# A change to a kernel

A Trainium2 kernel in raw Bass. Each change is traced through the code before it is run; then its result is given, and at the end why.

## The inputs

From the reference program:

~~~python
kernel_name = 'mk_prb_d2_jaxref_r4_2d0a06'
~~~

The reference program's inputs, by name, type and shape:

~~~text
L0_attn_seq_embeddings: float32 [8, 1024, 256]
L0_attn_in_proj_w: float32 [1024, 256]
L0_attn_conv_w: float32 [512, 1, 4]
L0_attn_conv_b: float32 [512]
L0_attn_x_proj_w: float32 [96, 512]
L0_attn_dt_proj_w: float32 [512, 64]
L0_attn_dt_proj_b: float32 [512]
L0_attn_A_log: float32 [512, 16]
L0_attn_D: float32 [512]
L0_attn_out_proj_w: float32 [256, 512]
L0_attn_ffn_w1: float32 [1024, 256]
L0_attn_ffn_b1: float32 [1024]
L0_attn_ffn_w2: float32 [256, 1024]
L0_attn_ffn_b2: float32 [256]
L0_ffn_scores: float32 [1024, 8]
L0_ffn_expert_weights: float32 [1024, 2]
L0_ffn_top_experts: int32 [1024, 2]
L0_ffn_w1: float32 [256, 2048]
L0_ffn_w2: float32 [2048, 256]
L1_attn_qkv_w: float32 [256, 768]
L1_attn_qkv_b: float32 [768]
L1_attn_w1_write: float32 [256, 64]
L1_attn_w2_write: float32 [256, 64]
L1_attn_w1_read: float32 [256, 64]
L1_attn_w2_read: float32 [256, 64]
L1_attn_memv_w: float32 [256, 256]
L1_attn_memv_b: float32 [256]
L1_attn_memg_w: float32 [256, 16]
L1_attn_memg_b: float32 [16]
L1_attn_mem_scale: float32 [16]
L1_attn_out_w: float32 [256, 256]
L1_attn_out_b: float32 [256]
L1_attn_J: float32 [6, 6]
L1_attn_decays: float32 [16]
L1_ffn_W1: float32 [1024, 256]
L1_ffn_b1: float32 [1024]
L1_ffn_W2: float32 [256, 1024]
L1_ffn_b2: float32 [256]
L1_ffn_scale: float32 []
~~~

## The kernel

This version passes the check below. Parts that the changes do not touch are left out, as marked.

~~~python
from contextlib import ExitStack
import concourse.bass as bass
from concourse import mybir
F32 = mybir.dt.float32
F32R = mybir.dt.float32r
BF16 = mybir.dt.bfloat16
ALU = mybir.AluOpType
ACT = mybir.ActivationFunctionType
AX_X = mybir.AxisListType.X
P = 128
B, S, D = 8, 1024, 256
NT = S // P
KD = D // P
HALF = 512
NC = S // HALF
TC = HALF // P
DI, NS, DTR, NCONV = 512, 16, 64, 4
MI = DI // P
FF = 1024
MF = FF // P
ME = 2048 // P
H, DH, NG = 16, 16, 8
# ... lines 23 to 26 left out
FCH = 3
# ... lines 28 to 46 left out
def ring_plan(units):
    plan, owner, count = {}, {}, {"a": 0, "v": 0}
    for n, (name, banks, drainers) in enumerate(units):
        need = {"a": 0, "v": 0}
        for bank in banks:
# ... lines 52 to 55 left out
        for bank in banks:
            owner[bank] = {who: count[who] for who in drainers}
        assert name not in plan
        plan[name] = (banks, n + 1, need, dict(owner[banks[0]]))
# ... lines 60 to 66 left out
    return out
def fill(c, n):
    if c == 0:
        return None
    if n < MF:
        return ("h", c - 1, n)
    if OUT_FROM <= n < OUT_FROM + TC:
# ... lines 74 to 99 stand in the diff
            names += [(("h", c, m), "a") for m in range(MF)]
            names += [(("o", c, t), "v") for t in range(TC)]
            names += [(("mu",), "v"), (("var",), "v")]
        out += narrow(names)
    return out
def layer1_names():
    out = [(("1",) + u, "a") for u in LN_UNITS]
    for t in range(NT):
        out += [(("pa", t), "av"), (("pb", t), "av")]
# ... lines 109 to 113 left out
    out += [(("qk", 0, i, c), "av") for i in range(2) for c in range(NC)]
# ... lines 115 to 143 left out
    plan, at = [], 0
    for u, (_, _, jt) in enumerate(EXPS):
# ... lines 146 to 159 left out
RING_COLS = 3 * S
EXPS_AT = exps_plan()
# ... lines 162 to 179 left out
ROW_PLAN = ring_plan(_units)
def lo_count(u, who):
    return sum(1 for e in EXPS[:u] if (e[2] in LO_POOL) == (who == "p"))
def build(nc, x_in, w_in, p_in, moe1_in, moe2_in, resid, out):
    ctx = ExitStack()
    with ctx:
        def sb(name, shape, dt=F32, where=ctx):
            return where.enter_context(nc.sbuf_tensor(name, shape, dt))
        def sem(name):
            return ctx.enter_context(nc.semaphore(name))
        w_all = sb("w_all", [P, W_COLS])
        mlp0_at = -(-nc.sbuf_base // 32) * 32
        sb("mlp0_place", [P, W_ALL_COLS - W_COLS + 8])
        p_all = sb("p_all", [P, P_COLS])
        x_row = sb("x_row", [P, NT, D])
        xT = sb("xT", [P, KD, S + 1])
# ... lines 196 to 202 stand in the diff
        ln_mv = sb("ln_mv", [P, NT, 2])
        ln_std = sb("ln_std", [P, NT])
        ln_rstd = sb("ln_rstd", [P, NT])
        row_stats = sb("row_stats", [P, NT, 6])
        row_mv = sb("row_mv", [P, 2])
        row_q = sb("row_q", [P, 8])
        def weight(name, k=None):
# ... lines 210 to 212 left out
        def param(name):
            a, b = P_AT[name]
            return p_all[:, a:b]
        ident = param("ident")
        arena_at = -(-nc.sbuf_base // 32) * 32
        arena_end = nc.sbuf_usable_end // 32 * 32
        sb("arena", [P, (arena_end - arena_at) // 4])
        def place(at, *buffers):
            views = []
            for name, shape, *dt in buffers:
                views.append(nc.alloc_sbuf_tensor_at(name, shape, dt[0] if dt else F32, offset=at))
                n = 4
                for extent in shape[1:]:
                    n *= extent
                at += -(-n // 32) * 32
            assert at <= arena_end, (at, arena_end)
            return views + [at]
        w_mlp0, = place(mlp0_at, ("w_mlp0", [P, W_ALL_COLS - W_COLS]))[:-1]
        k_odd, = place(mlp0_at, ("k_odd", [P, SLOTS, S], F32R))[:-1]
        w_up0 = w_mlp0[:, 0:KD * FF].rearrange("p (k n) -> p k n", k=KD)
        w_down0 = w_mlp0[:, KD * FF:].rearrange("p (k n) -> p k n", k=MF)
# ... lines 234 to 244 stand in the diff
            ("rden", [P, NT, 2]), ("seq", [P, NT, 2, DH]), ("smax", [P, NT, H]))
        vals_pad = vals[:, NT * H * VC:]
        vals_by_head = vals[:, 0:NT * H * VC].rearrange("p (t h s d) -> p t h s d", t=NT, h=H, s=2)
        even, odd, odd_hi = (rows[0:8, 0, :].bitcast(F32), rows[0:8, 1, 0:D].bitcast(F32),
                             rows[0:8, 1, D:2 * D].bitcast(F32))
        neg_hi, neg_lo = rows[32:34, 0, :], rows[32:34, 1, :]
        (xn1, pt1, pt2, outer, lines, norm, linesT, jlines, feat_w, feat_r, gsum, prod, gate_in, mem_in,
         gate8, _) = place(
# ... lines 253 to 258 left out
        qs, k_even, pt_at = place(body_at, ("qs", [P, SLOTS, S], F32R), ("k_even", [P, SLOTS, S], F32R))
        exps, exps_hi, *parts1, oT, _ = place(
            pt_at, ("exps", [P, RING_COLS]), ("exps_hi", [P, RING_COLS], F32R),
            *[(f"part1{i}", [P, S], F32R) for i in range(4)], ("oT", [P, S]))
        ks = [k_even, k_odd]
        exps_lo, _ = place(pt_at, ("exps_lo", [P, RING_COLS], F32R))
        *parts0, _ = place(pt_at, *[(f"part0{i}", [P, S], F32R) for i in range(4)])
        parts = [parts0, parts1]
        zT, g1, g2, h1, done, _ = place(
            body_at, ("zT", [P, KD, S]), ("g1", [P, KD, FF]), ("g2", [P, MF, D]), ("h1", [P, 3, HALF]),
# ... lines 269 to 274 stand in the diff
        params_in = sem("params_in")
        weights_in = sem("weights_in")
        mlp0_in = sem("mlp0_in")
        moe_in = sem("moe_in")
        setup_v = sem("setup_v")
        setup_a = sem("setup_a")
# ... lines 281 to 288 left out
        ring_filled = sem("ring_filled")
        drained_a = sem("drained_a")
        drained_v = sem("drained_v")
        ln_var = sem("ln_var")
        ln_sqrt = sem("ln_sqrt")
        xn_done = sem("xn_done")
        resid_in = sem("resid_in")
        resid_out = sem("resid_out")
        pad_zero = sem("pad_zero")
        tap_done = sem("tap_done")
# ... lines 299 to 306 stand in the diff
        skip_done = sem("skip_done")
        decay_done = sem("decay_done")
        driven = sem("driven")
        scanned = sem("scanned")
        weighed = sem("weighed")
        state_read = sem("state_read")
# ... lines 313 to 337 left out
        vals_done = sem("vals_done")
        oT_done = sem("oT_done")
        seq_done = sem("seq_done")
        z_done = sem("z_done")
        out_sum = sem("out_sum")
        out_left = sem("out_left")
        q_in = [sem(f"q_in{g}") for g in range(NG)]
        k_in = [sem(f"k_in{g}") for g in range(NG)]
        neg_in = [sem(f"neg_in{g}") for g in range(NG)]
# ... lines 347 to 359 stand in the diff
                nc.tensor.wait_ge(drained_a, need["a"])
            if need["v"]:
                nc.tensor.wait_ge(drained_v, need["v"])
            return ps[:, banks[0]:banks[-1] + 1, :].rearrange("p b n -> p (b n)")
        def full(eng, plan, unit):
            banks, ready, _, _ = plan[unit]
            eng.wait_ge(ring_filled, ready)
            return ps[:, banks[0]:banks[-1] + 1, :].rearrange("p b n -> p (b n)")
        def drained(eng, plan, unit, who):
            eng.wait_ge(drained_a if who == "a" else drained_v, plan[unit][3][who])
        chain = {"v": 0, "a": 0, "p": 0}
        def link(who, ins):
            chain[who] += 1
            signal = {"v": chain_v, "a": chain_a, "p": chain_p}[who]
            ins.then_inc(signal, 1)
            {"v": nc.vector, "a": nc.scalar, "p": nc.gpsimd}[who].wait_ge(signal, chain[who])
        def end_round(eng, n, leader=False):
            chain.update(v=0, a=0, p=0)
            eng.sem_inc(round_done, 1)
            if leader:
# ... lines 380 to 382 left out
                eng.sem_inc(round_go, 1)
            else:
                eng.wait_ge(round_go, n)
                eng.sem_inc(round_seen, 1)
        def wide(ap, middle):
            return ap.unsqueeze(1).broadcast_to([ap.shape[0], middle, ap.shape[1]])
# ... lines 389 to 402 left out
        def _(sp):
            sp.dma_start(p_all[:, :], p_in).then_inc(params_in, 16)
            sp.dma_start(x_row[:, :, :], x_in[0].rearrange("(t p) d -> p t d", p=P)).then_inc(x_loaded, 16)
            sp.dma_start(moe1[:, :, :], moe1_in).then_inc(moe_in, 16)
            sp.dma_start(moe2[:, :, :], moe2_in).then_inc(moe_in, 16)
            sp.dma_start(w_all[:, :], w_in[:, 0:W_COLS]).then_inc(weights_in, 16)
            sp.dma_start(w_mlp0[:, :], w_in[:, W_COLS:]).then_inc(weights_in, 16)
            sp.dma_start(resid[1:B], x_in[1:B]).then_inc(resid_out, 16)
            sp.dma_start(resid[B], x_in[0]).then_inc(resid_out, 16)
            sp.wait_ge(x_loaded, 16)
            sp.wait_ge(acc_read, 2 * NC)
            sp.dma_start(resid[0].rearrange("(t p) d -> p t d", p=P), x_row[:, :, :]).then_inc(resid_out, 16)
            sp.wait_ge(resid_out, 48)
            end_round(sp, 1, leader=True)
# ... lines 417 to 422 stand in the diff
                    sp.dma_start(even[r:r + 1, (r % 4) * D:(r % 4 + 1) * D], xn1[1 + 2 * r:2 + 2 * r, 0, :])\
                      .then_inc(rows_in, 16)
                sp.dma_start(odd, xn1[2:18:2, 0, :]).then_inc(rows_in, 16)
                sp.dma_start(odd_hi[4:8, :], xn1[10:18:2, 0, :]).then_inc(rows_in, 16)
                sp.wait_ge(k_odd_clear, 1)
                sp.wait_ge(stacks_clear, 1)
                def stack(g):
                    group = g // 4
                    q_hi, q_lo, k_hi, k_lo = parts[group]
                    for i in range(2):
                        for who in "av":
                            drained(sp, ROW_PLAN, ("qk", group, i, 1), who)
                    if g >= SLOTS:
                        full(sp, ROW_PLAN, ("st", 2 * (g - SLOTS) + 1, LAST_TILE))
                        for row in (48, 112):
                            sp.dma_start(qs[row:row + 2, g % SLOTS, :].bitcast(F32),
                                         k_odd[0:2, g % SLOTS, :].bitcast(F32)).then_inc(q_in[g], 16)
# ... lines 440 to 448 left out
                def maxima_rows(g):
                    for who in "av":
                        drained(sp, ROW_PLAN, ("mt", g), who)
                    for row, part in ((48, neg_hi), (49, neg_lo)):
                        sp.dma_start(qs[row:128:64, g % SLOTS, :].bitcast(F32), part.bitcast(F32))\
                          .then_inc(neg_in[g], 16)
# ... lines 455 to 464 left out
                sp.wait_ge(pt_read, H * NT)
                sp.dma_start(mix[:, :, :], resid[bass.ds(b + 1, 1), :, :].rearrange("a (t p) d -> p (a t) d", p=P))\
                  .then_inc(x_loaded, 16)
                for i in range(NT // 2):
                    sp.wait_ge(out_sum, i + 1)
                    sp.dma_start(
                        out[bass.ds(b, 1), 2 * i * P:(2 * i + 2) * P, :].rearrange("a (t p) d -> p (a t) d", p=P),
                        done[:, i, :, :]).then_inc(out_left, 16)
                    if i == 0:
                        sp.dma_start(w_mlp0[:, :], w_in[:, W_COLS:]).then_inc(mlp0_in, 16)
                sp.wait_ge(out_left, 16 * (NT // 2))
                sp.wait_ge(mlp0_in, 16)
                end_round(sp, b + 2, leader=True)
        @block.tensor
        def _(pe):
            mm, tp = nc.tensor.matmul, nc.tensor.transpose
            def normalised_T(plan, prefix, xn, base):
                for unit in LN_UNITS:
                    _, c, k = unit
# ... lines 484 to 488 left out
                    last.then_inc(ring_filled, 1)
            def mlp(plan, tag, c, n_hidden, up, src, down, hidden, base, fresh):
                for m in range(n_hidden + 1):
                    if m < n_hidden:
# ... lines 493 to 495 left out
                        last.then_inc(ring_filled, 1)
                    if m >= 1:
                        j = m - 1
                        drained(pe, plan, (tag, c, j), "a")
                        for tt in range(TC):
                            last = mm(acc_tile(tt), hidden[:, (base + j) % 3, tt * P:(tt + 1) * P], down[:, j, :],
                                      start=(fresh and j == 0 and tt % 2 == 0), stop=(j == n_hidden - 1),
                                      skip_group_check=True)
                        last.then_inc(h_read, 1)
            pe.wait_ge(params_in, 16)
            normalised_T(MOE_PLAN, (), mix, 0)
            pe.wait_ge(moe_in, 32)
            for c in range(NC):
                drained(pe, MOE_PLAN, ("xt", c, 1), "a")
                if c:
                    pe.wait_ge(acc_read, 2 * c)
# ... lines 512 to 518 stand in the diff
                plan = ROW_PLAN
                w = weight("in", KD)
                drained(pe, plan, ("xt", c, 1), "a")
                for m in range(MI):
                    bank = claim(plan, ("xm", c, m))
                    for k in range(KD):
                        last = mm(bank, w[:, k, m * P:(m + 1) * P], xT[:, k, tokens(TC * c, HALF)],
                                  start=(k == 0), stop=(k == KD - 1))
                    last.then_inc(ring_filled, 1)
                for t in range(TC):
                    bank = claim(plan, ("res", c, t))
                    for k in range(KD):
                        last = mm(bank, xT[:, k, tokens(TC * c + t)], w[:, k, DI:2 * DI],
                                  start=(k == 0), stop=(k == KD - 1))
                    last.then_inc(ring_filled, 1)
                w = weight("xproj", MI)
                bank = claim(plan, ("xd", c))
                for m in range(MI):
                    pe.wait_ge(silu_done, MI * c + m + 1)
                    last = mm(bank[0:DTR + 2 * NS, :], w[:, m, :], xm[:, m, :], start=(m == 0), stop=(m == MI - 1))
                last.then_inc(ring_filled, 1)
# ... lines 540 to 581 stand in the diff
                        if d == 0:
                            pe.wait_ge(y_gated, TC * c + t + 1)
                        last = tp(bank[:, t * P:(t + 1) * P], gate[:, t, d * P:(d + 1) * P], ident)
                    last.then_inc(ring_filled, 1)
                w = weight("oproj", MI)
                drained(pe, plan, ("yt", c, MI - 1), "a")
                for k in range(KD):
                    bank = claim(plan, ("m", c, k))
                    for d in range(MI):
                        last = mm(bank, w[:, d, k * P:(k + 1) * P], yT[:, d, :], start=(d == 0), stop=(d == MI - 1))
                    last.then_inc(ring_filled, 1)
                drained(pe, plan, ("m", c, KD - 1), "a")
                if c == NC - 1:
                    for m in range(MF):
# ... lines 596 to 598 left out
            def mlp0_up(c, m):
# ... lines 600 to 602 left out
                last.then_inc(ring_filled, 1)
            def mlp0_down(c, t):
# ... lines 605 to 612 left out
                last.then_inc(ring_filled, 1)
            def attention():
                plan = ROW_PLAN
                u = 0
                for e in EVENTS:
                    kind, h = e[0], e[1]
                    g = h // 2
                    if kind == "sm":
                        it = e[2]
                        both = claim(plan, e)
                        if it == 0 and h % 2 == 0:
                            pe.wait_ge(q_in[g], 96 if g < SLOTS else 128)
                            pe.wait_ge(k_in[g], 96)
                        width = (it + 1) * P
                        for at in range(0, width, HALF):
                            n = min(HALF, width - at)
                            mm(both[:, at:at + n], qs[:, g % SLOTS, it * P:(it + 1) * P],
                               ks[h % 2][:, g % SLOTS, at:at + n], start=True, stop=(at + n < width),
                               skip_group_check=True)
                        mm(both[:, it * P:width], ident_b[:, :], mask_b[:, 0, :], start=False, stop=True,
                           skip_group_check=True).then_inc(ring_filled, 1)
# ... lines 634 to 640 left out
                    elif kind == "st":
# ... lines 642 to 646 left out
                        for at in range(0, width, HALF):
                            n = min(HALF, width - at)
                            mm(both[:, at:at + n], ks[h % 2][:, g % SLOTS, jt * P:(jt + 1) * P],
                               qs[:, g % SLOTS, jt * P + at:jt * P + at + n], start=True, stop=(at > 0),
                               skip_group_check=True)
                        mm(both[:, 0:P], ident_b[:, :], mask_b[:, 1, :], start=False, stop=True,
                           skip_group_check=True).then_inc(ring_filled, 1)
                    elif kind == "pv":
# ... lines 655 to 660 left out
                        for part in (exps_hi, exps_lo):
# ... lines 662 to 666 left out
                            for at in (0, HALF):
# ... lines 668 to 670 left out
                                if lo < at + HALF:
                                    last = mm(pv_acc[:, lo:at + HALF], vals[:, first:first + VW],
# ... lines 673 to 675 left out
                                              skip_group_check=True)
# ... lines 677 to 686 left out
            def layer1():
# ... lines 688 to 690 left out
                for t in range(NT):
# ... lines 692 to 698 left out
                    for k in range(KD):
                        mm(bank[:, 0:D], xT[:, k, tokens(t)], tb[:, k, 0:D], start=(k == 0), stop=(k == KD - 1),
                           skip_group_check=True)
# ... lines 702 to 741 left out
                pick = param("sumpq").rearrange("p (c h) -> p c h", c=FCH)
# ... lines 743 to 763 left out
                for q in range(MF // 2):
# ... lines 765 to 768 left out
                    last.then_inc(ring_filled, 1)
                for c in range(NC):
                    if c:
                        pe.wait_ge(acc_read, 2 * c)
                    else:
                        drained(pe, plan, ("st", H - 1, LAST_TILE), "a")
                        drained(pe, plan, ("sm", H - 1, LAST_TILE), "v")
                    drained(pe, plan, ("zt", 1, c), "a")
                    for tt in range(TC):
                        for k in range(KD):
                            mm(acc_tile(tt), zT[:, k, (TC * c + tt) * P:(TC * c + tt + 1) * P],
                               weight("out", KD)[:, k, :], start=(tt % 2 == 0 and k == 0), stop=False,
                               skip_group_check=True)
                    drained(pe, plan, ("e2", MF // 2 - 1), "v")
                    mlp(plan, "g", c, MF, g1, [xT[:, k, tokens(TC * c, HALF)] for k in range(KD)], g2, h1,
                        MF * c, False)
            with pe.Fori(0, B) as b:
# ... lines 786 to 790 left out
                mm(bank[:, 0:1], param("mean"), row_mv[:, 0:1], start=True, stop=True).then_inc(ring_filled, 1)
                bank = claim(ROW_PLAN, ("var",))
                pe.wait_ge(row_sum, 2)
                mm(bank[:, 0:1], param("mean"), row_q[:, 1:2], start=True, stop=True).then_inc(ring_filled, 1)
# ... lines 795 to 797 left out
        def _(act):
            def f(out_, in_, func, **kw):
                return nc.scalar.activation(out_, in_, func, **kw)
# ... lines 801 to 803 left out
            def keep_xT(plan, prefix):
                for unit in LN_UNITS:
                    _, c, k = unit
                    bank = full(act, plan, prefix + unit)
                    f(xT[:, k, tokens(TC * c, HALF)], bank, ACT.Copy).then_inc(drained_a, 1)
            def hidden(plan, tag, c, n_hidden, func, bias, dst, base):
                for m in range(n_hidden):
                    bank = full(act, plan, (tag, c, m))
                    if base + m >= 3:
                        act.wait_ge(h_read, base + m - 2)
                    kw = {"bias": bias[:, m:m + 1]} if bias is not None else {}
                    f(dst[:, (base + m) % 3, :], bank, func, **kw).then_inc(drained_a, 1)
            act.wait_ge(params_in, 16)
# ... lines 817 to 831 stand in the diff
                if c:
                    act.wait_ge(conv_done, 3 * MI)
                    f(raw[:, :, 0:NCONV - 1], raw[:, :, HALF:HALF + NCONV - 1], ACT.Copy).then_inc(pad_zero, 1)
                act.wait_ge(pad_zero, c + 1)
                taps = param("convw").rearrange("p (m k) -> p m k", m=MI)
                for m in range(MI):
                    bank = full(act, plan, ("xm", c, m))
                    f(raw[:, m, NCONV - 1:], bank, ACT.Copy).then_inc(tap_done, 1)
                    f(xm[:, m, :], bank, ACT.Identity, scale=taps[:, m, NCONV - 1:NCONV],
                      bias=param("convb")[:, m:m + 1]).then_inc(drained_a, 1)
                for t in range(TC):
                    bank = full(act, plan, ("res", c, t))
                    if t == 0 and c:
                        drained(act, plan, ("yt", c - 1, MI - 1), "a")
                    f(gate[:, t, :], bank, ACT.Silu).then_inc(drained_a, 1)
                for m in range(MI):
# ... lines 848 to 876 stand in the diff
                        f(h0[:, m, :], full(act, plan, step), ACT.Identity, bias=param("fb1")[:, m:m + 1])\
                            .then_inc(drained_a, 1)
# ... lines 879 to 884 stand in the diff
                for k in range(KD):
                    bank = full(act, plan, ("m", c, k))
                    f(mT[:, k, :], bank, ACT.Copy).then_inc(drained_a, 1)
                if c == NC - 1:
                    for m in range(MF):
                        ins = f(h0[:, m, :], full(act, plan, ("h", c, m)), ACT.Gelu, bias=param("fb1")[:, m:m + 1])
                        ins.then_inc(drained_a, 1)
                    drained(act, plan, ("h", c, MF - 1), "a")
                    act.sem_inc(gelu_done, 1)
            def attention():
                plan = ROW_PLAN
                u = 0
                for e in EVENTS:
                    if e[0] == "mt":
                        g = e[1]
                        both = full(act, plan, e)
                        if g:
                            act.wait_ge(neg_in[g - 1], 32)
                        f(neg_hi, both[0:2, :], ACT.Copy, scale=-1.0).then_inc(drained_a, 1)
                    elif e[0] == "st":
                        h, jt = e[1], e[2]
                        both = full(act, plan, e)
                        if u == 0:
                            for slot in range(SLOTS):
                                act.wait_ge(q_in[slot], 96)
                                act.wait_ge(k_in[slot], 96)
# ... lines 911 to 913 left out
                        f(exps[:, at:at + width], both[:, 0:width], ACT.Exp,
                          scale=float(DH) ** -0.5).then_inc(drained_a, 1)
                        drained(act, plan, e, "a")
# ... lines 917 to 919 left out
            def layer1():
# ... lines 921 to 923 left out
                for t in range(NT):
                    bank = full(act, plan, ("pa", t))
                    f(pt1[:, t, 64:128], bank[:, D:D + 64], ACT.Copy).then_inc(tap_done, 1)
                    f(pt2[:, t, :], bank[:, D + 64:D + 192], ACT.Copy).then_inc(drained_a, 1)
                    bank = full(act, plan, ("pb", t))
                    f(pt1[:, t, 0:64], bank[:, D:D + 64], ACT.Copy).then_inc(drained_a, 1)
# ... lines 930 to 967 left out
        def _(dve):
            V = nc.vector
            def normalise(x, xn, n):
# ... lines 971 to 979 left out
                for t in range(NT):
                    V.tensor_scalar(xn[:, t, :], x[:, t, :], ln_mv[:, t, 0:1], ln_rstd[:, t:t + 1], ALU.subtract,
                                    ALU.mult).then_inc(xn_done, 1)
            V.memset(xT[:, :, 0:1], 0.0).then_inc(setup_v, 1)
            dve.wait_ge(params_in, 16)
            V.tensor_tensor(out_bias[:, :], param("outb"), param("gb2"), ALU.add).then_inc(setup_v, 1)
# ... lines 986 to 990 left out
            for c in range(NC):
                dve.wait_ge(h_read, ME * (c + 1))
                for tt in range(TC):
                    t = TC * c + tt
                    ins = V.scalar_tensor_tensor(x_row[:, t, :], acc_tile(tt), ew_sum[:, t:t + 1], x_row[:, t, :],
                                                 ALU.mult, ALU.add)
# ... lines 997 to 1000 left out
            def layer0(c):
                plan = ROW_PLAN
                taps = param("convw").rearrange("p (m k) -> p m k", m=MI)
                for k in range(NCONV - 1):
                    for m in range(MI):
                        step = 3 * MI * c + MI * k + m
                        if k == 0:
                            drained(dve, plan, ("xm", c, m), "a")
                        else:
                            dve.wait_ge(conv_done, step + 1 - MI)
# ... lines 1011 to 1020 stand in the diff
                    V.tensor_scalar(du[:, m, :], bank, bias[:, m:m + 1], CAP, ALU.add, ALU.min)\
                        .then_inc(dl_clamped, 1)
                for m in range(MI):
                    bank = full(dve, plan, ("dl", c, m))
                    dve.wait_ge(dl_log, MI * c + m + 1)
                    V.scalar_tensor_tensor(delta[:, m, :], bank, bias[:, m:m + 1], du[:, m, :], ALU.add, ALU.max)\
                        .then_inc(drained_v, 1)
# ... lines 1028 to 1054 stand in the diff
                    for t in range(TC):
                        mixed(c, t)
            def mixed(c, tt):
                t = TC * c + tt
                bank = full(dve, ROW_PLAN, ("o", c, tt))
                V.tensor_tensor(mix[:, t, :], bank[:, 0:D], param("fb2"), ALU.add).then_inc(drained_v, 1)
                drained(dve, ROW_PLAN, ("o", c, tt), "v")
                V.bn_stats(row_stats[:, t, :], mix[:, t, :]).then_inc(tile_mixed, 1)
            def finish_layer0():
                dve.wait_ge(tile_mixed, NT)
                V.bn_aggr(row_mv[:, :], row_stats[:, :, :].rearrange("p a b -> p (a b)")).then_inc(row_sum, 1)
                bank = full(dve, ROW_PLAN, ("mu",))
                dve.wait_ge(row_sum, 1)
                V.tensor_copy(row_q[:, 0:1], bank[:, 0:1]).then_inc(drained_v, 1)
                drained(dve, ROW_PLAN, ("mu",), "v")
                link("v", V.tensor_tensor(row_q[:, 4:5], row_mv[:, 0:1], row_q[:, 0:1], ALU.subtract))
# ... lines 1071 to 1073 left out
                V.tensor_scalar(row_q[:, 2:3], bank[:, 0:1], EPS, None, ALU.add).then_inc(drained_v, 1)
                drained(dve, ROW_PLAN, ("var",), "v")
                dve.sem_inc(ln_var, 1)
# ... lines 1077 to 1093 left out
            def keep_lo(g):
                for i, (hi, lo) in enumerate((parts[g][0:2], parts[g][2:4])):
                    for c in range(NC):
                        bank = full(dve, ROW_PLAN, ("qk", g, i, c))
                        drained(dve, ROW_PLAN, ("qk", g, i, c), "a")
                        half = slice(c * HALF, (c + 1) * HALF)
                        V.scalar_tensor_tensor(lo[:, half], bank, param("qkb")[:, 2 * i + g:2 * i + g + 1],
                                               hi[:, half].bitcast(F32), ALU.add, ALU.subtract)\
                            .then_inc(drained_v, 1)
# ... lines 1103 to 1157 left out
            def attention():
                plan = ROW_PLAN
                u = made = 0
                for e in EVENTS:
                    kind = e[0]
# ... lines 1163 to 1167 left out
                    elif kind == "lo":
                        if e[2] not in LO_POOL:
                            dve.wait_ge(exps_hi_done, made + 1)
                            at, width, _ = EXPS_AT[made]
# ... lines 1172 to 1190 left out
                    elif kind == "ot":
# ... lines 1192 to 1194 left out
                        V.tensor_tensor(seq[:, :, :, :], bank[:, :, :, 0:DH],
                                        rden[:, :, :].unsqueeze(3).broadcast_to([P, NT, 2, DH]), ALU.mult)\
                            .then_inc(drained_v, 1)
                        drained(dve, plan, e, "v")
                        part = z[:, :, g * 2 * DH:(g + 1) * 2 * DH]
                        last = V.tensor_tensor(part, part, seq[:, :, :, :].rearrange("p t h d -> p t (h d)"), ALU.add)
                last.then_inc(z_done, 1)
            def layer1():
# ... lines 1203 to 1207 left out
                scale = param("scale")
                w1, w2 = weight("g1", KD), weight("g2", MF)
                for k in range(KD):
                    for c in range(NC):
                        bank = full(dve, plan, ("e1", k, c))
                        half = slice(c * HALF, (c + 1) * HALF)
                        V.scalar_tensor_tensor(g1[:, k, half], bank, scale, w1[:, k, half], ALU.mult, ALU.add)\
                            .then_inc(drained_v, 1)
                for q in range(MF // 2):
                    bank = full(dve, plan, ("e2", q))
                    V.scalar_tensor_tensor(g2[:, 2 * q:2 * q + 2, :], bank.rearrange("p (k n) -> p k n", k=2), scale,
                                           w2[:, 2 * q:2 * q + 2, :], ALU.mult, ALU.add).then_inc(drained_v, 1)
# ... lines 1220 to 1223 left out
                for c in range(NC):
                    dve.wait_ge(h_read, MF * (c + 1))
                    for a in range(2):
                        i = 2 * c + a
                        V.tensor_tensor(done[:, i, :, :], ps[:, a, :].rearrange("p (t d) -> p t d", t=2),
                                        x_row[:, 2 * i:2 * i + 2, :], ALU.add).then_inc(out_sum, 1)
                        dve.wait_ge(out_sum, i + 1)
                        dve.sem_inc(acc_read, 1)
            with dve.Fori(0, B) as b:
                V.memset(raw[:, :, 0:NCONV - 1], 0.0).then_inc(pad_zero, 1)
                for c in range(NC):
                    layer0(c)
                finish_layer0()
                layer1()
                end_round(dve, b + 2)
        @block.gpsimd
        def _(pool):
            G = nc.gpsimd
# ... lines 1242 to 1263 stand in the diff
                link("p", G.memset(k_odd[0:64, :, :].bitcast(F32), 0.0))
                G.memset(k_odd[64:128, :, :].bitcast(F32), 1.0).then_inc(k_odd_clear, 1)
                pool.wait_ge(k_odd_clear, 1)
                G.memset(odd_hi, 0.0)
                G.memset(even, 0.0).then_inc(l1_clear, 1)
                G.memset(vals_by_head[:, :, :, 0, DH].bitcast(F32), 1.0)
                G.memset(vals_by_head[:, :, :, 1, DH].bitcast(F32), 0.0)
                G.memset(vals_pad.bitcast(F32), 0.0)
                for t in range(NT):
                    drained(pool, plan, ("pb", t), "a")
# ... lines 1274 to 1277 left out
                    G.tensor_tensor(outer[:, t % 2], a.unsqueeze(3).broadcast_to([P, 2 * H, 4, 4]),
# ... lines 1279 to 1282 left out
                G.tensor_copy(vals_by_head[:, :, :, 0, 0:DH], by_head).then_inc(vals_hi, 1)
                pool.wait_ge(vals_hi, 1)
                G.tensor_tensor(vals_by_head[:, :, :, 1, 0:DH], by_head,
                                vals_by_head[:, :, :, 0, 0:DH].bitcast(F32), ALU.subtract).then_inc(vals_done, 1)
                pool.wait_ge(vals_done, 1)
                pool.wait_ge(lines_done, 1)
                products(G, feat_r, lines[:, :, H:2 * H, :]).then_inc(feat_r_done, 1)
# ... lines 1290 to 1294 left out
                G.memset(k_even[32:64, :, :].bitcast(F32), 1.0).then_inc(stacks_clear, 1)
                pool.wait_ge(stacks_clear, 1)
                for u, (_, _, jt) in enumerate(EXPS):
                    if jt in LO_POOL:
                        pool.wait_ge(exps_hi_done, u + 1)
                        at, width, _ = EXPS_AT[u]
# ... lines 1301 to 1313 left out
def kernel(**inputs):
# ... lines 1315 to 1343 left out
    pick = np.zeros((P, 2 * NS), f32)
    for n in range(2 * NS):
        pick[n, n] = pick[2 * NS + n, n] = 1.0
# ... lines 1347 to 1383 left out
~~~

## The check

Each version is built for the chip and then run in the instruction-level simulator with its race detector on. The run must end, and the outputs must be finite and agree with the reference within bounds. A version can fail by a data race, a semaphore race, a deadlock, NaN or inf, wrong values, a read of memory that it has not written, or a refusal by the build. The simulator fills memory that was never written with NaN and refuses most reads of bytes that still belong to an earlier tile. The race detector takes semaphore waits and drains, with what follows from them, as order. Queue order serves between TensorE's matmuls and transposes, except in the row-tile case below; on another engine it does not order a compute instruction's write after an earlier compute instruction's read, whatever the distance. It also counts as data races, when nothing orders them, two engines on one PSUM bank and 32-partition quadrant, reads included; two matmuls from different row tiles of one tiling mode into one bank and quadrant; and two Pool instructions in which different Q7 cores both read or both write the same 16 partitions, the cores being counted from each operand's start partition. A wait on an engine's compute instruction covers its earlier compute instructions. Most reads of SBUF or PSUM bytes last written under another tensor's name are refused, padding included.

## Change 1, to the kernel above

~~~diff
--- before.py
+++ after.py
@@ -74,26 +74,25 @@
         return ("o", c - 1, n - OUT_FROM)
     return None
 OUT_FROM = MF + 2
+BC_SLOTS = 3
+DBU_SLOTS = 2
+DECAY_BANKS = (4, 5, 6)
+W_SLOTS = 6
+def step_of(c, n, d):
+    return (c * NS + n) * MI + d
+def piece_of(c, u, d):
+    return (c * (NS + 1) + u) * MI + d
 def layer0_units():
     out = narrow([(u, "a") for u in LN_UNITS])
-    def b_unit(c, n):
-        return (("B", c, n), [4], "a")
-    def c_unit(c, n):
-        return (("C", c, n), [5 + n % 2], "v")
     for c in range(NC):
         names = [(("xm", c, m), "a") for m in range(MI)]
         names += [(("res", c, t), "a") for t in range(TC)]
-        names += [(("xd", c), "v")]
+        names += [(("xd", c), "av")]
         names += [(("dl", c, m), "v") for m in range(MI)]
         out += narrow(names)
-        out += [b_unit(c, 0), c_unit(c, 0), b_unit(c, 1), c_unit(c, 1)]
         for n in range(NS):
-            if n + 2 < NS:
-                out += [b_unit(c, n + 2)]
             if fill(c, n):
                 out += [(fill(c, n), [7], "a" if n < MF else "v")]
-            if n + 2 < NS:
-                out += [c_unit(c, n + 2)]
         names = [(("yt", c, m), "a") for m in range(MI)]
         names += [(("m", c, k), "a") for k in range(KD)]
         if c == NC - 1:
@@ -196,7 +195,6 @@
         neg_a = sb("neg_a", [P, MI * NS])
         ident_b = sb("ident_b", [P, P], BF16)
         mask_b = sb("mask_b", [P, 2, P], BF16)
-        pick_r = sb("pick_r", [2 * 2 * NS, 2 * NS], F32R)
         out_bias = sb("out_bias", [P, D])
         ew_sum = sb("ew_sum", [P, NT])
         ln_stats = sb("ln_stats", [P, NT, 6])
@@ -234,11 +232,12 @@
         _, moe1, moe2, moe_h, _ = place(
             arena_at, ("mix_place", [P, NT, D]), ("moe1", [P, KD, ME * P]), ("moe2", [P, ME, D]),
             ("moe_h", [P, 3, HALF]))
-        (mix, raw, xm, delta, du, gate, dt_low, bc_parts, b_wide, decay, state, carry, mT, h0, _) = place(
+        (mix, raw, xm, delta, du, gate, dt_low, bc_rows, bc_wide, drive, heavy, carry, mT, h0, _) = place(
             arena_at, ("mix", [P, NT, D]), ("raw", [P, MI, NCONV - 1 + HALF]), ("xm", [P, MI, HALF]),
             ("delta", [P, MI, HALF]), ("du", [P, MI, HALF]), ("gate", [P, TC, DI]), ("dt_low", [DTR, HALF]),
-            ("bc_parts", [4 * NS, HALF], F32R), ("b_wide", [P, 3, HALF]), ("decay", [P, 2, MI, HALF]),
-            ("state", [P, 3, MI, HALF]), ("carry", [P, NS, MI]), ("mT", [P, KD, HALF]), ("h0", [P, MF, HALF]))
+            ("bc_rows", [2 * NS, HALF]), ("bc_wide", [P, BC_SLOTS, 2, HALF]), ("drive", [P, DBU_SLOTS, MI, HALF]),
+            ("heavy", [P, W_SLOTS, HALF]), ("carry", [P, NS, MI]), ("mT", [P, KD, HALF]), ("h0", [P, MF, HALF]))
+        bc_dram = nc.dram_tensor("bc_dram", (NC, NS, 2, HALF), F32, kind="Internal").ap()
         yT = xm
         (vals, z, rows, rden, seq, smax, body_at) = place(
             arena_at, ("vals", [P, NT * H * VC + VW], F32R), ("z", [P, NT, D]), ("rows", [P, 2, S], F32R),
@@ -269,6 +268,8 @@
             ("done", [P, NT // 2, 2, D]))
         ps = ctx.enter_context(nc.psum_tensor("ps", [P, 8, 512], F32))
         y_acc = ps[:, 0:4, :]
+        def state_bank(k):
+            return ps[:, DECAY_BANKS[k % len(DECAY_BANKS)], :]
         pv_acc = ps[0:VW, 2:4, :].rearrange("p b n -> p (b n)")
         def acc_tile(tt):
             return ps[:, tt // 2, (tt % 2) * D:(tt % 2 + 1) * D]
@@ -299,8 +300,9 @@
         conv_done = sem("conv_done")
         silu_done = sem("silu_done")
         gate_done = sem("gate_done")
-        bc_hi = sem("bc_hi")
-        dt_done = sem("dt_done")
+        bc_saved = sem("bc_saved")
+        bc_in = [sem(f"bc_in{i}") for i in range(BC_SLOTS)]
+        carried = sem("carried")
         dl_clamped = sem("dl_clamped")
         dl_log = sem("dl_log")
         du_done = sem("du_done")
@@ -347,13 +349,13 @@
         per_round = [
             x_loaded, mlp0_in, chain_v, chain_a, chain_p, ring_filled, drained_a,
             drained_v, ln_var, ln_sqrt, xn_done, resid_in, pad_zero,
-            tap_done, conv_done, silu_done, gate_done, bc_hi, dt_done,
+            tap_done, conv_done, silu_done, gate_done, bc_saved, carried,
             dl_clamped, dl_log, du_done, skip_done, decay_done, driven,
             scanned, weighed, state_read, y_gated, gelu_done, tile_mixed, h_read, acc_read,
             row_sum, l1_clear, rows_in, outer_done, lines_read, lines_sq,
             lines_sqrt, gates_read, lines_done, feat_w_done, feat_r_done, sig_done, k_odd_clear, stacks_clear,
             pt_read, exps_hi_done, exps_lo_v, exps_lo_p, v_summed, vals_hi,
-            vals_done, oT_done, seq_done, z_done, out_sum, out_left] + q_in + k_in + neg_in
+            vals_done, oT_done, seq_done, z_done, out_sum, out_left] + q_in + k_in + neg_in + bc_in
         def claim(plan, unit):
             banks, _, need, _ = plan[unit]
             if need["a"]:
@@ -417,6 +419,18 @@
             with sp.Fori(0, B) as b:
                 sp.dma_start(x_row[:, :, :], resid[bass.ds(b, 1), :, :].rearrange("a (t p) d -> p (a t) d", p=P))\
                   .then_inc(resid_in, 16)
+                for c in range(NC):
+                    drained(sp, ROW_PLAN, ("xd", c), "a")
+                    sp.dma_start(bc_dram[c].rearrange("n w t -> w n t"), bc_rows[:, :]).then_inc(bc_saved, 16)
+                    sp.wait_ge(bc_saved, 16 * (c + 1))
+                    for n in range(NS):
+                        j = c * NS + n
+                        if j >= BC_SLOTS:
+                            sp.wait_ge(driven, j - BC_SLOTS + 1)
+                            sp.wait_ge(weighed, MI * (j - BC_SLOTS + 1))
+                        sp.dma_start(bc_wide[:, j % BC_SLOTS, :, :],
+                                     bc_dram[c, n:n + 1].broadcast_to([P, 2, HALF]))\
+                          .then_inc(bc_in[j % BC_SLOTS], 16)
                 sp.wait_ge(xn_done, 1)
                 sp.wait_ge(l1_clear, 1)
                 for r in range(8):
@@ -512,7 +526,7 @@
                 mlp(MOE_PLAN, "h", c, ME, moe1, [xT[:, k, tokens(TC * c, HALF)] for k in range(KD)], moe2, moe_h,
                     ME * c, True)
             pe.wait_ge(weights_in, 32)
-            pe.wait_ge(setup_a, 6)
+            pe.wait_ge(setup_a, 5)
             pe.wait_ge(setup_v, 3)
             end_round(pe, 1)
             def layer0(c):
@@ -540,42 +554,32 @@
                 w = weight("dt")
                 for m in range(MI):
                     bank = claim(plan, ("dl", c, m))
-                    pe.wait_ge(dt_done, c + 1)
+                    if m == 0:
+                        drained(pe, plan, ("xd", c), "v")
                     mm(bank, w[0:DTR, m * P:(m + 1) * P], dt_low[:, :], start=True, stop=True)\
                         .then_inc(ring_filled, 1)
-                def spread(name, n):
-                    bank = claim(plan, (name, c, n))
-                    col = n if name == "B" else NS + n
-                    mm(bank, pick_r[:, col:col + 1].broadcast_to([4 * NS, P]), bc_parts[:, :],
-                       start=True, stop=True).then_inc(ring_filled, 1)
-                def add_y(u):
-                    for d in range(MI):
-                        for t in range(TC):
-                            last = mm(y_acc[:, t, d * P:(d + 1) * P],
-                                      state[:, (c * (NS + 1) + u) % 3, d, t * P:(t + 1) * P], ident,
-                                      is_transpose=True, start=(u == 0 and d == 0), stop=(u == NS),
-                                      skip_group_check=True)
+                def add_y(u, d):
+                    slot = piece_of(c, u, d) % W_SLOTS
+                    for t in range(TC):
+                        last = mm(y_acc[:, t, d * P:(d + 1) * P], heavy[:, slot, t * P:(t + 1) * P], ident,
+                                  is_transpose=True, start=(u == 0 and d == 0), stop=(u == NS),
+                                  skip_group_check=True)
                     last.then_inc(state_read, 1)
-                drained(pe, plan, ("xd", c), "v")
-                for n in range(2):
-                    spread("B", n)
-                    spread("C", n)
                 if c:
                     pe.wait_ge(y_gated, TC * c)
-                pe.wait_ge(skip_done, c + 1)
-                add_y(0)
+                for d in range(MI):
+                    pe.wait_ge(skip_done, MI * c + d + 1)
+                    add_y(0, d)
                 for n in range(NS):
-                    if n + 2 < NS:
-                        spread("B", n + 2)
                     step = fill(c, n)
                     if step and step[0] == "h":
                         mlp0_up(*step[1:])
                     elif step:
                         mlp0_down(*step[1:])
-                    pe.wait_ge(weighed, c * NS + n + 1)
-                    if n + 2 < NS:
-                        spread("C", n + 2)
-                    add_y(n + 1)
+                    for d in range(MI):
+                        pe.wait_ge(weighed, step_of(c, n, d) + 1)
+                        add_y(n + 1, d)
+                pe.wait_ge(carried, NS * MI)
                 for d in range(MI):
                     bank = claim(plan, ("yt", c, d))
                     for t in range(TC):
@@ -817,15 +821,14 @@
             f(ident_b[:, :], ident, ACT.Copy).then_inc(setup_a, 1)
             f(mask_b[:, 0, :], param("mask"), ACT.Copy).then_inc(setup_a, 1)
             f(mask_b[:, 1, :], param("maskt"), ACT.Copy).then_inc(setup_a, 1)
-            f(pick_r[:, :], param("pick")[0:4 * NS, :], ACT.Copy).then_inc(setup_a, 1)
             f(neg_a[:, :], param("alog"), ACT.Exp).then_inc(setup_a, 1)
-            act.wait_ge(setup_a, 5)
+            act.wait_ge(setup_a, 4)
             f(neg_a[:, :], neg_a[:, :], ACT.Copy, scale=-1.0).then_inc(setup_a, 1)
             deviation(1)
             keep_xT(MOE_PLAN, ())
             for c in range(NC):
                 hidden(MOE_PLAN, "h", c, ME, ACT.Gelu_apprx_tanh, None, moe_h, ME * c)
-            act.wait_ge(setup_a, 6)
+            act.wait_ge(setup_a, 5)
             end_round(act, 1)
             def layer0(c):
                 plan = ROW_PLAN
@@ -848,29 +851,31 @@
                     act.wait_ge(conv_done, 3 * MI * c + 2 * MI + m + 1)
                     f(xm[:, m, :], xm[:, m, :], ACT.Silu).then_inc(silu_done, 1)
                 bank = full(act, plan, ("xd", c))
-                f(bc_parts[0:2 * NS, :], bank[DTR:DTR + 2 * NS, :], ACT.Copy).then_inc(bc_hi, 1)
+                if c:
+                    act.wait_ge(bc_saved, 16 * c)
+                f(bc_rows[:, :], bank[DTR:DTR + 2 * NS, :], ACT.Copy).then_inc(drained_a, 1)
                 for m in range(MI):
                     act.wait_ge(dl_clamped, MI * c + m + 1)
                     link("a", f(du[:, m, :], du[:, m, :], ACT.Exp))
                 for m in range(MI):
                     f(du[:, m, :], du[:, m, :], ACT.Ln, bias=1.0).then_inc(dl_log, 1)
-                def b_wide_copy(n):
-                    j = c * NS + n
-                    bank = full(act, plan, ("B", c, n))
-                    if j >= 3:
-                        act.wait_ge(driven, j - 2)
-                    f(b_wide[:, j % 3, :], bank, ACT.Copy).then_inc(drained_a, 1)
-                b_wide_copy(0)
+                def keep_carry(k):
+                    act.wait_ge(weighed, k + 1)
+                    f(carry[:, k // MI, k % MI:k % MI + 1], state_bank(k)[:, HALF - 1:HALF], ACT.Copy)\
+                        .then_inc(carried, 1)
+                banks = len(DECAY_BANKS)
                 drained(act, plan, ("dl", c, MI - 1), "v")
                 for n in range(NS):
-                    j = c * NS + n
-                    if j >= 2:
-                        act.wait_ge(scanned, MI * (j - 1))
                     for d in range(MI):
-                        f(decay[:, j % 2, d, :], delta[:, d, :], ACT.Exp,
-                          scale=neg_a[:, d * NS + n:d * NS + n + 1]).then_inc(decay_done, 1)
-                    if n + 1 < NS:
-                        b_wide_copy(n + 1)
+                        k = step_of(c, n, d)
+                        if k >= banks:
+                            if c == 0:
+                                keep_carry(k - banks)
+                                act.wait_ge(carried, k - banks + 1)
+                            else:
+                                act.wait_ge(weighed, k - banks + 1)
+                        f(state_bank(k), delta[:, d, :], ACT.Exp, scale=neg_a[:, d * NS + n:d * NS + n + 1])\
+                            .then_inc(decay_done, 1)
                     step = fill(c, n - 1) if n else None
                     if step and step[0] == "h":
                         m = step[2]
@@ -879,6 +884,9 @@
                     if c and n == MF:
                         drained(act, plan, ("h", c - 1, MF - 1), "a")
                         f(h0[:, :, :], h0[:, :, :], ACT.Gelu).then_inc(gelu_done, 1)
+                if c == 0:
+                    for k in range(step_of(1, 0, 0) - banks, step_of(1, 0, 0)):
+                        keep_carry(k)
                 for d in range(MI):
                     bank = full(act, plan, ("yt", c, d))
                     f(yT[:, d, :], bank, ACT.Copy).then_inc(drained_a, 1)
@@ -1011,10 +1019,7 @@
                         V.scalar_tensor_tensor(xm[:, m, :], raw[:, m, k:k + HALF], taps[:, m, k:k + 1], xm[:, m, :],
                                                ALU.mult, ALU.add).then_inc(conv_done, 1)
                 bank = full(dve, plan, ("xd", c))
-                dve.wait_ge(bc_hi, c + 1)
-                V.tensor_copy(dt_low[:, :], bank[0:DTR, :]).then_inc(dt_done, 1)
-                V.tensor_tensor(bc_parts[2 * NS:4 * NS, :], bank[DTR:DTR + 2 * NS, :],
-                                bc_parts[0:2 * NS, :].bitcast(F32), ALU.subtract).then_inc(drained_v, 1)
+                V.tensor_copy(dt_low[:, :], bank[0:DTR, :]).then_inc(drained_v, 1)
                 bias = param("dtb")
                 for m in range(MI):
                     bank = full(dve, plan, ("dl", c, m))
@@ -1028,27 +1033,33 @@
                 for m in range(MI):
                     drained(dve, plan, ("dl", c, m), "v")
                     V.tensor_tensor(du[:, m, :], delta[:, m, :], xm[:, m, :], ALU.mult).then_inc(du_done, 1)
+                def weigh(k):
+                    j, d = k // MI, k % MI
+                    piece = piece_of(c, j - c * NS + 1, d)
+                    dve.wait_ge(scanned, k + 1)
+                    dve.wait_ge(bc_in[j % BC_SLOTS], 16 * (j // BC_SLOTS + 1))
+                    if piece >= W_SLOTS:
+                        dve.wait_ge(state_read, piece - W_SLOTS + 1)
+                    V.tensor_tensor(heavy[:, piece % W_SLOTS, :], bc_wide[:, j % BC_SLOTS, 1, :], state_bank(k),
+                                    ALU.mult).then_inc(weighed, 1)
+                if c:
+                    dve.wait_ge(carried, NS * MI)
                 for n in range(NS):
                     j = c * NS + n
-                    slot = (c * (NS + 1) + n + 1) % 3
                     dve.wait_ge(driven, j + 1)
                     for d in range(MI):
-                        dve.wait_ge(decay_done, MI * j + d + 1)
-                        V.tensor_tensor_scan(state[:, slot, d, :], decay[:, j % 2, d, :], state[:, slot, d, :],
+                        k = step_of(c, n, d)
+                        dve.wait_ge(decay_done, k + 1)
+                        V.tensor_tensor_scan(state_bank(k), state_bank(k), drive[:, j % DBU_SLOTS, d, :],
                                              carry[:, n, d:d + 1] if c else 0.0, ALU.mult, ALU.add)\
                             .then_inc(scanned, 1)
-                    dve.wait_ge(scanned, MI * (j + 1))
-                    if c == 0:
-                        link("v", V.tensor_copy(carry[:, n, :], state[:, slot, :, HALF - 1]))
-                    bank = full(dve, plan, ("C", c, n))
-                    V.tensor_tensor(state[:, slot, :, :], state[:, slot, :, :], wide(bank, MI), ALU.mult)\
-                        .then_inc(weighed, 1)
-                    dve.wait_ge(weighed, j + 1)
-                    dve.sem_inc(drained_v, 1)
+                        if n or d:
+                            weigh(k - 1)
                     step = fill(c, n - 1) if n else None
                     if step and step[0] == "o":
                         mixed(*step[1:])
-                dve.wait_ge(state_read, (c + 1) * (NS + 1))
+                weigh(step_of(c, NS - 1, MI - 1))
+                dve.wait_ge(state_read, piece_of(c + 1, 0, 0))
                 for t in range(TC):
                     V.tensor_tensor(gate[:, t, :], y_acc[:, t, :], gate[:, t, :], ALU.mult).then_inc(y_gated, 1)
                 if c == NC - 1:
@@ -1242,22 +1253,21 @@
             end_round(pool, 1)
             def layer0(c):
                 plan = ROW_PLAN
-                w = c * (NS + 1)
-                pool.wait_ge(silu_done, MI * (c + 1))
-                if c:
-                    pool.wait_ge(state_read, w - 2)
                 for d in range(MI):
-                    last = G.tensor_scalar(state[:, w % 3, d, :], xm[:, d, :], param("dskip")[:, d:d + 1], None,
-                                           ALU.mult)
-                last.then_inc(skip_done, 1)
+                    piece = piece_of(c, 0, d)
+                    pool.wait_ge(silu_done, MI * c + d + 1)
+                    if piece >= W_SLOTS:
+                        pool.wait_ge(state_read, piece - W_SLOTS + 1)
+                    G.tensor_scalar(heavy[:, piece % W_SLOTS, :], xm[:, d, :], param("dskip")[:, d:d + 1], None,
+                                    ALU.mult).then_inc(skip_done, 1)
                 pool.wait_ge(du_done, MI * (c + 1))
                 for n in range(NS):
-                    j, w = c * NS + n, c * (NS + 1) + n + 1
-                    drained(pool, plan, ("B", c, n), "a")
-                    if w >= 3:
-                        pool.wait_ge(state_read, w - 2)
-                    G.tensor_tensor(state[:, w % 3, :, :], du[:, :, :], wide(b_wide[:, j % 3, :], MI), ALU.mult)\
-                        .then_inc(driven, 1)
+                    j = c * NS + n
+                    pool.wait_ge(bc_in[j % BC_SLOTS], 16 * (j // BC_SLOTS + 1))
+                    if j >= DBU_SLOTS:
+                        pool.wait_ge(scanned, MI * (j - DBU_SLOTS + 1))
+                    G.tensor_tensor(drive[:, j % DBU_SLOTS, :, :], du[:, :, :],
+                                    wide(bc_wide[:, j % BC_SLOTS, 0, :], MI), ALU.mult).then_inc(driven, 1)
             def layer1():
                 plan = ROW_PLAN
                 pool.wait_ge(xn_done, 1)
~~~

### Trace

1. Hunks in order.
 - Constants: `BC_SLOTS` 3, `DBU_SLOTS` 2, three banks 4, 5, 6, `W_SLOTS` 6. The B and C ring units go, and `xd` becomes "av".
 - `pick_r` goes. `bc_parts`, `b_wide`, `decay`, `state` become `bc_rows`, `bc_wide`, `drive`, `heavy` plus the DRAM tensor `bc_dram`.
 - `state_bank(k)` is added. Semaphores `bc_hi`, `dt_done` become `bc_saved`, `carried`, `bc_in[3]`, all in `per_round`.
 - SP saves and broadcasts the rows. `setup_a` targets fall by one.
 - PE drops the spreads and reads `heavy` piece by piece.
 - ACT writes decay into PSUM and copies carries. DVE scans in place in PSUM and weighs into `heavy`. Pool writes skip pieces and `drive`.

2. Space. Old four buffers per partition: 2048 + 6144 + 16384 + 24576 = 49152 bytes. New: 2048 + 12288 + 16384 + 12288 = 43008. The arena use shrinks and only `carry`, `mT`, `h0` move down 6144 bytes. Layer 1 overlays them only after `finish_layer0`, which waits `tile_mixed` NT, so PE has finished reading `h0` and `mT`. Every new name is rewritten each round before it is read.

3. Setup counts. Three copies plus the Exp make 4, matching `act.wait_ge(setup_a, 4)`. The scaling copy makes 5, matching both later waits.

4. Do ACT and DVE collide on the `xd` bank now that `bc_hi` is gone? ACT reads `bank[DTR:DTR + 2 * NS, :]`, partitions 64–95, quadrant 2. DVE reads `bank[0:DTR, :]`, partitions 0–63, quadrants 0 and 1. The Trainium skill's page "PSUM — Partial Sum Buffer" states that different quadrants of one bank may be accessed together. DVE's former read of 64–95 is removed, so they are disjoint. PE's next claim of that bank takes both counts through "av", a form `qk` already uses. `dt_low` is guarded by `drained(pe, plan, ("xd", c), "v")`, and its c=1 rewrite follows `full` of xd(1), later in PE's order than the old dl matmuls.

5. The DRAM round trip. SP waits `xd` drained by ACT, so `bc_rows` is written. Row w*16+n goes to `bc_dram[c][n][w]`; w=0 is B and w=1 is C, matching old columns n and NS+n. The reads follow `sp.wait_ge(bc_saved, 16 * (c + 1))`, as the DMA page requires of a dependent DMA. For c=1 ACT waits `bc_saved` 16 before rewriting `bc_rows`; the second save is issued only after that rewrite, so no other increment meets the wait. Is the operand form legal? The destination is [2,16,512] and the source [32,512]: equal count 16384, source partitions in dim 0, row-major order equal. Whether the builder insists on equal shapes is not printed; this remains a risk. The broadcast read is [128,2,512] on both sides, and a source may repeat.

6. `bc_wide` slots. j=3, slot 0: SP waits `driven` 1 and `weighed` 4, so both readers of j=0 are done. j=16, slot 1: waits 14 and 56, readers of j=13 done. j=31: waits 29 and 116. Consumers wait 16*(j//3+1): j=3 needs 32. The next increment of that semaphore comes only after both consumers passed their waits, so it has one DMA in flight.

7. First PSUM use of banks 4–6. Could a ring unit still be there? ACT waits `drained(act, plan, ("dl", c, MI - 1), "v")`. DVE drains are in order, so all four dl units are read. The body of `narrow` is left out, so its bank list is unseen; `y_acc` holds 0–3 and fills use 7, and four dl units over four banks would cover 4–6. PE's claims chain back ACT's own reads of earlier units.

8. Bank rotation, c=0. k=0,1,2 write banks 4,5,6. k=3: `keep_carry(0)` waits `weighed` 1, copies column 511 of bank 4, waits `carried` 1, then writes bank 4. DVE meanwhile has scan(1), scan(2), weigh(1) on banks 5 and 6. k=63: keep 60, `carried` 61, bank 4. The tail loop keeps 61, 62, 63, giving 64. For c=1, k=64: waits `weighed` 62, and the prior ring chain covers the rest; k=67 waits 65; k=127 waits 125. DVE's scan(k) after its own weigh(k-3) read is ordered through `weighed`, ACT and `decay_done`. No two engines share a bank.

9. Return of banks to PE. For c=0 `pe.wait_ge(carried, NS * MI)` covers ACT's last reads, and `weighed` 64 covers DVE. For c=1 `carried` is already 64, but no carry reads remain; `weighed` 128 covers all. DVE's c=1 scans read `carry` after `dve.wait_ge(carried, NS * MI)`. The next round's overwrite is behind the barrier.

10. `heavy` slots. Pool writes pieces 0–3; k=0 is piece 4, k=1 piece 5, k=2 piece 6 in slot 0 with `state_read` 1. k=63 is piece 67, wait 62. c=1 skip: piece 68, slot 2, wait 63, so piece 62 is read. k=64: u=1, piece 72, slot 0, wait 67, piece 66 read. PE increments once per piece in that order, total 68 per half, matching `piece_of(c + 1, 0, 0)`. Writes by Pool and DVE to a slot are joined through PE's read.

11. `drive` and `du`. j=2 waits `scanned` 4, j=31 waits 120; correct for two slots. DVE rewrites `du` in c=1 after waiting `driven` 16. `delta` is rewritten after `decay_done` 64 was awaited. `xm`'s Pool reads precede `yT` through `skip_done`, PE, DVE and yt.

12. Operands. The scan takes one PSUM input, SBUF `drive` and a SBUF or immediate start; weigh takes one PSUM and one SBUF input. The VectorE limit of one PSUM tensor input holds. Output is fp32. Pool touches SBUF only. PE transposes fp32, with each y bank started once at u=0, d=0.

13. Is there a cycle? DVE order is scan(k), weigh(k-1). scan(3) needs decay(3), which needs weighed 1, given after scan(1). Fill at c=1, n=11: PE claims bank 7 after o at n=10 is drained, which DVE does after scan 47 and weigh 46 (local). Weigh 46 is piece 50 and needs 45 pieces read; PE has read 48 before that claim. The h claim at n needs ACT past decay 4n+3, hence weighed 4n+1, piece 4n+4, reads 4n-1; PE has 4n+4. To reuse a `bc_wide` slot SP needs only progress of Pool and DVE. No cycle.

14. Counts after removal. DVE's `drained_v` order is xd, dl, o, as the units. ACT's is xm, res, xd, h, yt, m. No printed wait on `bc_hi`, `dt_done`, B or C remains.

15. Weighing. No ordering, value or lifetime fault was found. The riskiest new access is ACT's decay write into a bank just scanned and weighed, closed by `act.wait_ge(weighed, k - banks + 1)` and, for c=0, `keep_carry` with its `carried` wait. Remaining doubts are the unequal DMA shapes and the unseen `narrow`. The forecast is a pass.

Verdict before the run: it passes the check (chance of passing: 82 in 100).

### Result

The version passed the check. It also gave the right result on a Trainium2 chip.

## Why change 1 passed

A near version failed with a data race:

~~~text
PsumBankConflict: PSUM bank conflict (core 0): DVE READ(ps) and the earlier Activation READ(ps) both use PSUM bank 4, partitions 0-31, and nothing orders them: the earlier instruction is Activation instruction #75 and engine DVE is only synchronized with Activation instructions through #73.
Prior Instruction I-4320 : ACT Activation wait:S[scanned]>=1 out=[dt.float32@carry_66_set:[[64, 128], [1, 1]]] in=[dt.float32@ps_set+2559:[[4096, 128], [1, 1]], 0, 1, 0] func=ActivationFunctionType.Copy  update:S[carried]++1
[cut]
~~~

From that version to this one:

~~~diff
--- before.py
+++ after.py
@@ -580,4 +580,5 @@
                         pe.wait_ge(weighed, step_of(c, n, d) + 1)
                         add_y(n + 1, d)
+                pe.wait_ge(carried, NS * MI)
                 for d in range(MI):
                     bank = claim(plan, ("yt", c, d))
@@ -860,5 +861,5 @@
                     f(du[:, m, :], du[:, m, :], ACT.Ln, bias=1.0).then_inc(dl_log, 1)
                 def keep_carry(k):
-                    act.wait_ge(scanned, k + 1)
+                    act.wait_ge(weighed, k + 1)
                     f(carry[:, k // MI, k % MI:k % MI + 1], state_bank(k)[:, HALF - 1:HALF], ACT.Copy)\
                         .then_inc(carried, 1)
@@ -871,5 +872,7 @@
                             if c == 0:
                                 keep_carry(k - banks)
-                            act.wait_ge(weighed, k - banks + 1)
+                                act.wait_ge(carried, k - banks + 1)
+                            else:
+                                act.wait_ge(weighed, k - banks + 1)
                         f(state_bank(k), delta[:, d, :], ACT.Exp, scale=neg_a[:, d * NS + n:d * NS + n + 1])\
                             .then_inc(decay_done, 1)
~~~

The easiest place to break is the carry copy. At c=0 ACT's `keep_carry(k)` reads column 511 of the bank that DVE scans in place and then reads again in `weigh(k)`. The rule comes from the check and the PSUM skill page: two engines may not be on one bank and quadrant together, reads included.

The near version waited `scanned, k + 1`. The message shows ACT's copy with `scanned>=1` at offset 2559, which is 4*512+511: bank 4, k=0. The DVE instruction is not named beyond READ(ps); it is likely `weigh(0)`, which waits on the same `scanned` 1.

This version has `act.wait_ge(weighed, k + 1)`, so ACT reads after DVE's last read of that bank.

The way back is closed too. `act.wait_ge(carried, k - banks + 1)` puts the next decay write after the copy, and DVE's next scan there waits `decay_done`. For k=61 to 63, `pe.wait_ge(carried, NS * MI)`, with 64, comes before PE reclaims banks, and DVE waits for 64 before its c=1 scans. The near run names only the read pair; failures from the other two edits alone are not run.

The trace in hindsight. The forecast was right. Step 8 decided it: it follows `keep_carry(0)` waiting `weighed` 1 while DVE works on banks 5 and 6, then `carried` 1 before bank 4 is rewritten. Step 9 closes the tail with 64 carries. Step 15 ranks the decay write as riskiest; the near run broke on the carry read, which the same lines protect. Step 7 rested on the left-out body of `narrow`, and step 5 left open whether the builder accepts [2,16,512] against [32,512]. The build and pass settle the shape doubt; they show no conflict on banks 4 to 6 at the hand-over from the ring.

To carry over. When a second engine reads a PSUM bank and quadrant that another engine still uses, make it wait for that engine's last access to them, a plain read included, and make the next writer wait for the second reader.
